# A change to a kernel

A Trainium2 kernel in raw Bass. Each change is traced through the code before it is run; then its result is given, and at the end why.

## The inputs

From the reference program:

~~~python
kernel_name = 'mk_xattn_seq_d4_seqx_r8_2c6d31'
~~~

The reference program's inputs, by name, type and shape:

~~~text
x: float32 [8, 256, 128]
ctx_768: float32 [8, 256, 96]
mask_BxS_bf0: bool [8, 256]
mask_BxS2_bf0: bool [8, 256]
L0_xattn_Wq1: float32 [128, 1024]
L0_xattn_Wk1: float32 [128, 1024]
L0_xattn_Wv1: float32 [128, 1024]
L0_xattn_Wo1: float32 [1024, 128]
L0_xattn_bo1: float32 [128]
L0_xattn_Wq2: float32 [128, 1024]
L0_xattn_Wk2: float32 [96, 1024]
L0_xattn_Wv2: float32 [96, 1024]
L0_xattn_Wo2: float32 [1024, 128]
L0_xattn_bo2: float32 [128]
L0_xattn_Wp: float32 [128, 1024]
L0_xattn_bp: float32 [1024]
L0_xattn_Wf: float32 [512, 128]
L0_xattn_bf: float32 [128]
L0_xattn_g1: float32 [128]
L0_xattn_b1: float32 [128]
L0_xattn_g2: float32 [128]
L0_xattn_b2: float32 [128]
L0_xattn_g3: float32 [128]
L0_xattn_b3: float32 [128]
L1_xattn_ln1_w: float32 [128]
L1_xattn_ln1_b: float32 [128]
L1_xattn_qkv_w: float32 [128, 384]
L1_xattn_qkv_b: float32 [384]
L1_xattn_proj_w: float32 [128, 128]
L1_xattn_proj_b: float32 [128]
L1_xattn_ln2_w: float32 [128]
L1_xattn_ln2_b: float32 [128]
L1_xattn_q_w: float32 [128, 128]
L1_xattn_q_b: float32 [128]
L1_xattn_k_w: float32 [96, 128]
L1_xattn_k_b: float32 [128]
L1_xattn_v_w: float32 [96, 128]
L1_xattn_v_b: float32 [128]
L1_xattn_out_w: float32 [128, 128]
L1_xattn_out_b: float32 [128]
L1_xattn_ln3_w: float32 [128]
L1_xattn_ln3_b: float32 [128]
L1_xattn_mlp1_w: float32 [128, 512]
L1_xattn_mlp1_b: float32 [512]
L1_xattn_mlp2_w: float32 [512, 128]
L1_xattn_mlp2_b: float32 [128]
L2_xattn_ln1_g: float32 [128]
L2_xattn_ln1_b: float32 [128]
L2_xattn_ln2_g: float32 [128]
L2_xattn_ln2_b: float32 [128]
L2_xattn_ln3_g: float32 [128]
L2_xattn_ln3_b: float32 [128]
L2_xattn_a1_wq: float32 [128, 1024]
L2_xattn_a1_wk: float32 [128, 1024]
L2_xattn_a1_wv: float32 [128, 1024]
L2_xattn_a1_wo: float32 [1024, 128]
L2_xattn_a1_bo: float32 [128]
L2_xattn_a2_wq: float32 [128, 1024]
L2_xattn_a2_wk: float32 [96, 1024]
L2_xattn_a2_wv: float32 [96, 1024]
L2_xattn_a2_wo: float32 [1024, 128]
L2_xattn_a2_bo: float32 [128]
L2_xattn_ff_w1: float32 [128, 1024]
L2_xattn_ff_b1: float32 [1024]
L2_xattn_ff_w2: float32 [512, 128]
L2_xattn_ff_b2: float32 [128]
L3_xattn_Wq: float32 [128, 128]
L3_xattn_bq: float32 [128]
L3_xattn_Wk: float32 [96, 128]
L3_xattn_bk: float32 [128]
L3_xattn_Wv: float32 [96, 128]
L3_xattn_bv: float32 [128]
L3_xattn_Wo: float32 [128, 128]
L3_xattn_bo: float32 [128]
L3_xattn_ln_g: float32 [128]
L3_xattn_ln_b: float32 [128]
L3_xattn_W1: float32 [128, 512]
L3_xattn_b1: float32 [512]
L3_xattn_W2: float32 [512, 128]
L3_xattn_b2: float32 [128]
~~~

## The kernel

This version passes the check below. Parts that the changes do not touch are left out, as marked.

~~~python
from contextlib import ExitStack
import numpy as np
import concourse.bass as bass
from concourse import mybir
F32 = mybir.dt.float32
F32R = mybir.dt.float32r
BF16 = mybir.dt.bfloat16
U8 = mybir.dt.uint8
ALU = mybir.AluOpType
ACT = mybir.ActivationFunctionType
AX = mybir.AxisListType
B, S, D, C = 8, 256, 128, 96
HEADS, DH, DS = 16, 64, 8
INNER = HEADS * DH
FF = 512
P = 128
NT = S // P
SLOTS = 2
ROUNDS = 2
TURNS = B // SLOTS // ROUNDS
EPS = 1e-5
PAIRS = HEADS // 2
PR_N, PT_N, QK_N, SM_N = 3, 2, 2, 3
BIG = -1.0e38
SMALL_SCALE = float(DS) ** -0.5
BIG_SCALE = float(DH) ** -0.5
PHASES = [(0, True, True), (0, False, True), (1, True, False), (1, False, False),
          (2, True, True), (2, False, True), (3, False, False)]
NP = len(PHASES)
BIGS = [p for p, ph in enumerate(PHASES) if ph[2]]
SMALLS = [p for p, ph in enumerate(PHASES) if not ph[2]]
PHASES = PHASES * ROUNDS
QUADS = HEADS // 4
LAYERS = 4
def rows_of(p):
    return D if PHASES[p][1] else C
def column_names():
    names = []
    for ln in range(10):
        names += [f"g{ln}", f"b{ln}"]
    for layer in range(LAYERS):
        names += [f"ffb{layer}_{j}" for j in range(8 if layer in (0, 2) else 4)]
    for p in SMALLS:
        for kind in ("qb", "qmb", "kb", "kmb"):
            names += [f"{kind}{p}_{g}" for g in range(QUADS)]
    names += ["mq", "mk", "neghalf0", "neghalf1"]
    return names
def row_names():
    names = [f"yo{p}" for p in range(NP)] + [f"fo{l}" for l in range(LAYERS)]
    for n, p in enumerate(SMALLS):
        names.insert(4 * n, f"vb{p}")
    return names
COLS = {n: i for i, n in enumerate(column_names())}
ROWS = {n: i for i, n in enumerate(row_names())}
ROW_W = (len(ROWS) + 3) // 4
class Tally:
    def __init__(self, sem, keys):
        self.sem, self.at, self.total = sem, {k: i + 1 for i, k in enumerate(keys)}, len(keys)
        assert len(self.at) == self.total
    def after(self, key, turn):
        return self.sem, turn * self.total + self.at[key]
    def last(self, keys):
        return max(keys, key=self.at.get)
Y_PARTS = 4
BLOCKS = [(p, s) for p in range(len(PHASES)) for s in range(SLOTS)]
UNITS = len(BLOCKS) * PAIRS
def unit(u):
    p, s = BLOCKS[u // PAIRS]
    return p, s, u % PAIRS
def first_unit(p, s):
    return BLOCKS.index((p, s)) * PAIRS
def big_number(p):
    return p // NP * len(BIGS) + BIGS.index(p % NP)
LN_BEFORE = {0: 0, 1: 1, 2: 3, 3: 4, 4: 6, 5: 7}
LN_FF = {0: 2, 1: 5, 2: 8, 3: 9}
def plan():
    pieces, step, ready = [], {}, {}
    def put(slot, kind, **kw):
        early = kind == "y" and PHASES[kw["p"]][2]
        piece = dict(kind=kind, slot=slot, start=slot - 2 * (Y_PARTS - 1) if early else slot, **kw)
        pieces.append(piece)
        return piece
    def normed(p, s, at, ln, source):
        x = put(at, "xn", p=p, s=s, of=source["kind"])
        h = put(at + 1, "h", s=s, ln=ln, x=x)
        return put(at + 2, "ht", s=s, h=h), at + 3
    def inputs_of(p, s, c, ht, old):
        if PHASES[p][2]:
            at = range(c, c + 4) if PHASES[p][1] else (old + 1, old + 3, old + 4, old + 5)
            for j in range(4):
                put(at[j], "v", p=p, s=s, j=j, h=ht)
            ready[p, s] = (c + 2) // 2
            return
        if PHASES[p][1]:
            order = [("q", 0, c), ("k", 0, c), ("v", 0, c + 1), ("v", 1, c + 1), ("q", 1, c + 2), ("k", 1, c + 2)]
        else:
            order = [("k", 0, old - 5), ("k", 1, old - 3), ("v", 0, old + 1), ("v", 1, old + 3),
                     ("q", 0, c), ("q", 1, c + 1)]
        for kind, j, at in order:
            put(at, kind, p=p, s=s, j=j, h=ht)
        ready[p, s] = (c + 3) // 2
    def after_phase(p, s, k):
        layer = PHASES[p][0]
        if not PHASES[p][2]:
            for g in range(QUADS):
                put(k - 13 + 4 * g, "odt", p=p, s=s, g=g)
            put(k, "oT", p=p, s=s)
            k += 1
        y = put(k, "y", p=p, s=s)
        if p % NP + 1 < NP and PHASES[p + 1][0] == layer:
            ht, c = normed(p, s, k + 1, LN_BEFORE[(p + 1) % NP], y)
            inputs_of(p + 1, s, c, ht, k)
            return
        ht, c = normed(p, s, k + 1, LN_FF[layer], y)
        if layer in (0, 2):
            gates = [put(c, "gate", layer=layer, s=s, j=j, h=ht) for j in range(2)]
            ffs = [put(c + 1 + j, "up", layer=layer, s=s, j=j, h=ht, gate=gates[j]) for j in range(2)]
            c += 3
        else:
            ffs = [put(c, "ff", layer=layer, s=s, j=j, h=ht) for j in range(2)]
            c += 2
        f = put(c, "f", p=p, s=s, layer=layer, ffs=ffs)
# ... lines 123 to 129 left out
        else:
            h = put(c + 1, "h", s=s, ln=None, x=f)
            ht, c = put(c + 2, "ht", s=s, h=h), c + 3
        inputs_of(p + 1, s, c, ht, k)
    def start(p, s, at):
        i = put(at, "in", p=p, s=s)
        ht, c = normed(p, s, at + 1, LN_BEFORE[0], i)
        inputs_of(p, s, c, ht, at)
# ... lines 138 to 140 left out
    for b, (p, s) in enumerate(BLOCKS):
# ... lines 142 to 145 left out
        after_phase(p, s, 2 * (now + 3))
    pieces.sort(key=lambda q: q["slot"])
    for n, q in enumerate(pieces):
        q["id"] = n
    return pieces, step
ORDER, STEP_OF = plan()
UNIT_AT = {i: u for u, i in STEP_OF.items()}
AUX_KINDS = ("odt", "oT", "y", "h", "gate", "up", "ff", "f", "q", "k", "v")
AUX = [q for q in ORDER if q["kind"] in AUX_KINDS]
SLOT = {}
for _q in ORDER:
    SLOT.setdefault(_q["slot"], []).append(_q)
Y_EARLY = {}
for _q in ORDER:
    if _q["kind"] == "y" and PHASES[_q["p"]][2]:
        for _part in range(Y_PARTS - 1):
            Y_EARLY.setdefault(_q["start"] + 2 * _part, []).append((_q, _part))
FIRST_STEP = min(SLOT) // 2
LAST_STEP = max(max(SLOT) // 2, STEP_OF[UNITS - 1] + 4)
def share_banks():
    used, held = [None, None], [-100, -100]
    for q in sorted(AUX, key=lambda q: (q["start"], q["kind"] == "y")):
        free = [b for b in range(2) if held[b] < q["start"]]
        assert free, q
        b = min(free, key=lambda b: used[b]["slot"] if used[b] else -100)
        q["bank"], q["before"] = b, used[b]
        used[b] = q
        if q["kind"] == "y":
            held[b] = q["slot"]
share_banks()
for _q in ORDER:
    if _q["kind"] == "ht":
        _q["h"]["ht"] = _q
def third_sum(q):
    return q["p"] % NP == NP - 1 and q.get("of", "y") == "y"
def dve_parts(q):
    k = q["kind"]
# ... lines 183 to 186 left out
    if k == "f":
        if q["p"] % NP + 1 not in LN_BEFORE:
            return ["x"]
        return ["x"] + ["st0", "st1", "mv0", "mv1", "ve"]
# ... lines 191 to 199 left out
def act_parts(q):
    k = q["kind"]
    if k == "in":
        return ["chi"]
    if k == "h":
        return ["h"]
    if k in ("gate", "ff", "q", "k"):
        return ["0", "1"]
    if k in ("v", "oT"):
        return [k]
    return []
def group_of(u):
    p, s, k = unit(u)
    return (p, s, k if PHASES[p][2] else k // 2)
GROUPS = list(dict.fromkeys(group_of(u) for u in range(UNITS)))
GROUP_END = {group_of(u): u for u in range(UNITS)}
BIG_UNITS = [u for u in range(UNITS) if PHASES[unit(u)[0]][2]]
SMALL_UNITS = [u for u in range(UNITS) if not PHASES[unit(u)[0]][2]]
HALVES = [(u, ab) for u in range(UNITS) for ab in range(2)]
BIG_HALVES = [(u, ab) for u in BIG_UNITS for ab in range(2)]
def find(kind, **kw):
    got = [q for q in ORDER if q["kind"] == kind and all(q.get(k) == v for k, v in kw.items())]
    assert len(got) == 1, (kind, kw, len(got))
    return got[0]
def build(nc, a, out):
    with ExitStack() as ctx:
        def sb(name, shape, dt=F32):
            return ctx.enter_context(nc.sbuf_tensor(name, shape, dt))
        def sem(name):
            return ctx.enter_context(nc.semaphore(name))
        qk_ring = [sb(f"qk_ring{i}", [P, 2, 2, INNER], F32R) for i in range(2)]
        wv_ring = sb("wv_ring", [P, 2, INNER], F32R)
        wo_ring = sb("wo_ring", [P, HEADS // 2, D])
        w_up = {l: sb(f"w_up{l}", [P, 2, 2 * FF if l in (0, 2) else FF], F32R) for l in range(LAYERS)}
        w_down = {l: sb(f"w_down{l}", [P, FF // P, D]) for l in range(LAYERS)}
        wq = {p: sb(f"wq{p}", [P, 2, QUADS * P], F32R) for p in SMALLS}
# ... lines 236 to 242 left out
        ident_bf = sb("ident_bf", [P, P], BF16)
        ident_r = sb("ident_r", [P, P], F32R)
        causal = sb("causal", [P, P], BF16)
        mask_rows = sb("mask_rows", [1, P], BF16)
# ... lines 247 to 280 left out
        ps_s = [ctx.enter_context(nc.psum_tensor(f"ps_s{i}", [P, NT, S], F32)) for i in range(3)]
        ps_w = ctx.enter_context(nc.psum_tensor("ps_w", [P, 2, NT, S], F32))
        ps_t = ps_w[:, 0, :, :].rearrange("p a b -> p (a b)")
        ps_q = ps_w[:, 1, :, :]
        ps_o = ctx.enter_context(nc.psum_tensor("ps_o", [P, 512], F32))
        ps_x = [ctx.enter_context(nc.psum_tensor(f"ps_x{i}", [P, 512], F32)) for i in range(2)]
        qk_dram = nc.dram_tensor("qk_scratch", [4, P, 2, 2, INNER], F32, kind="Internal").ap()
        wv_dram = nc.dram_tensor("wv_scratch", [4, P, 2, INNER], F32, kind="Internal").ap()
        CONST_OPS = 8
        SETUP_CONSTS = 7
        RESIDENT = LAYERS + len(SMALLS)
# ... lines 292 to 311 left out
        aux_ready = Tally(sem("aux_ready"), [q["id"] for q in AUX])
# ... lines 313 to 320 left out
        o_kept = Tally(sem("o_kept"), [g for g in GROUPS if PHASES[g[0]][2]])
        od_kept = Tally(sem("od_kept"), [g for g in GROUPS if not PHASES[g[0]][2]])
        dve_side = Tally(sem("dve_side"), [(q["id"], k) for q in ORDER for k in dve_parts(q)])
        pn_ready = Tally(sem("pn_ready"), BIG_HALVES)
        rstd_ready = Tally(sem("rstd_ready"),
                           [q["id"] for q in ORDER if "ve" in dve_parts(q)])
        def col(name):
            return cols[:, COLS[name]:COLS[name] + 1]
        def f32(ap):
            return ap.bitcast(F32)
        def scores_bank(u, ab):
            return ps_s[(2 * u + ab) % 3]
        def weights(u, ab):
            return pr[2 * (u % PR_N) + ab]
        def turned(u, ab):
            return pt[2 * (u % PT_N) + ab]
        def big(u):
            return u is not None and u >= 0 and PHASES[unit(u)[0]][2]
        def small(u):
            return u is not None and u >= 0 and not PHASES[unit(u)[0]][2]
        def causal_unit(u):
            p = unit(u)[0]
            return PHASES[p][0] == 1 and PHASES[p][1]
        areas = [v[0][:, 0:1024], v[0][:, 1024:2048], v[1][:, 0:1024], v[1][:, 1024:2048],
                 ot[:, :, :].rearrange("p a b -> p (a b)")[:, 0:1024],
                 ot[:, :, :].rearrange("p a b -> p (a b)")[:, 1024:2048],
                 ft[:, :, :].rearrange("p a b -> p (a b)")]
        NA = len(areas)
        def wide(ap):
            return ap.rearrange("p a b -> p (a b)")
# ... lines 351 to 355 left out
        for i in (2, 3, 0, 1):
            for k, (nm, sc) in enumerate((("wq", BIG_SCALE), ("wk", 1.0))):
                jobs.append(dict(src=a[f"{nm}{i}"], scale=sc, ring=i if k else None, first=i if not k else None,
                                 hi=qk_ring[i % 2][:, k, 0, :], lo=qk_ring[i % 2][:, k, 1, :], store=None))
            jobs.append(dict(src=a[f"wv{i}"], scale=1.0, store=i, ring=None, first=None,
                             hi=split_to[i][0], lo=split_to[i][1]))
        for l in range(LAYERS):
            jobs.append(dict(src=a[f"w_up{l}"], scale=1.0, store=None, ring=None, first=None,
                             hi=w_up[l][:, 0, :], lo=w_up[l][:, 1, :]))
        for p in SMALLS:
            for nm, w, sc in (("wq", wq, SMALL_SCALE), ("wk", wk, 1.0), ("wv", wv, 1.0)):
                jobs.append(dict(src=a[f"{nm}{p}s"], scale=sc, store=None, ring=None, first=None,
                                 hi=w[p][:, 0, :], lo=w[p][:, 1, :]))
        stores = [j for j, job in enumerate(jobs) if job["ring"] is not None or job["store"] is not None]
        late_stores = [j for j in stores if jobs[j]["ring"] in (0, 1) or jobs[j]["store"] == 0]
        stores = [j for j in stores if j not in late_stores]
        def raw(u):
            r, n = jobs[u]["src"].shape
            return areas[u % NA][0:r, 0:n]
        block = ctx.enter_context(nc.Block())
        @block.sync
        def _(sp):
# ... lines 378 to 388 left out
            def store(j):
                job = jobs[j]
                sp.wait_ge(raw_used, j + 1)
                if job["ring"] is not None:
                    i = job["ring"]
                    r = rows_of(BIGS[i])
# ... lines 395 to 401 left out
            for u, job in enumerate(jobs):
                if u >= NA:
                    while stores and stores[0] <= u - NA:
                        store(stores.pop(0))
                    sp.wait_ge(raw_used, u - NA + 1)
# ... lines 407 to 421 left out
                def load_inputs(r):
                    for s in range(SLOTS):
                        sp.wait_ge(x_taken, (turn * ROUNDS + r) * SLOTS + s + 1)
                        b = (turn * ROUNDS + r + 1) * SLOTS + s
                        sp.dma_start(x_in[s][:, :, :], a["x"][bass.ds(b, 1)].rearrange("o p t d -> (o p) t d")).then_inc(xin[s], 16)
                        sp.dma_start(c_in[s][:, :], a["c"][bass.ds(b, 1)].rearrange("o p t -> (o p) t")).then_inc(xin[s], 16)
                        sp.dma_start(m_in[s][:, :, :], a["m"][bass.ds(b, 1)]).then_inc(xin[s], 16)
# ... lines 429 to 434 left out
                        sp.wait_ge(wv_out[nxt], 32)
                        w = rows_of(BIGS[nxt])
                        sp.dma_start(f32(wv_ring[0:w, :, :]), wv_dram[nxt][0:w]).then_inc(wv_in, 16)
                        sp.wait_ge(*qk_ready.after(first_unit(p, SLOTS - 1) + PAIRS - 1, turn))
                        gi = (i + 2) % 4
                        sp.wait_ge(qk_out[i], 32)
                        sp.wait_ge(qk_out[gi], 32)
                        w = rows_of(BIGS[gi])
                        sp.dma_start(f32(qk_ring[i % 2][:, 0, :, :]), qk_dram[gi][:, 0, :, :]).then_inc(qk_in[i % 2], 16)
                        sp.dma_start(f32(qk_ring[i % 2][0:w, 1, :, :]), qk_dram[gi][0:w, 1, :, :]).then_inc(qk_in[i % 2], 16)
                        sp.wait_ge(*aux_ready.after(find("y", p=p, s=SLOTS - 1)["id"], turn))
                        sp.dma_start(wo_ring[:, :, :], a[f"wo{nxt}"]).then_inc(wo_in, 16)
                        if i == 0:
                            load_inputs(r)
                    for s in range(SLOTS):
                        sp.wait_ge(*dve_side.after((find("f", p=r * NP + NP - 1, s=s)["id"], "x"), turn))
                        b = (turn * ROUNDS + r) * SLOTS + s
                        sp.dma_start(out[bass.ds(b, 1)].rearrange("o p t d -> (o p) t d"), x3[:, :, :]).then_inc(out_done, 16)
            sp.wait_ge(out_done, 16 * (B + 1))
            for s in range(SLOTS):
                sp.wait_ge(xin[s], 48 * (ROUNDS * TURNS + 1))
            sp.wait_ge(qk_in[0], 32 * (2 * ROUNDS * TURNS) + 16)
            sp.wait_ge(qk_in[1], 32 * (2 * ROUNDS * TURNS) + 16)
            sp.wait_ge(wv_in, 16 * (4 * ROUNDS * TURNS + 1))
            sp.wait_ge(wo_in, 16 * (4 * ROUNDS * TURNS + 1))
        @block.tensor
        def _(pe):
            def three(o, w_hi, w_lo, m_hi, m_lo, start=True, stop=True):
                pe.matmul(o, w_hi, m_lo, start=start, stop=False)
                pe.matmul(o, w_lo, m_hi, start=False, stop=False)
                return pe.matmul(o, w_hi, m_hi, start=False, stop=stop)
            pe.wait_ge(const_in, 16 * SETUP_CONSTS)
            pe.wait_ge(raw_used, len(jobs))
            pe.wait_ge(const_done, CONST_OPS)
            with pe.Fori(0, TURNS) as turn:
                def source(q):
                    p, s = q["p"], q["s"]
                    if q["kind"] == "q" or PHASES[p][1]:
                        return ht[s], D
                    return ct[s], C
                def source_made(q):
                    p, s = q["p"], q["s"]
                    if q["kind"] == "q" or PHASES[p][1]:
                        return q["h"]["id"], "lo"
                    return find("in", p=p // NP * NP, s=s)["id"], "clo"
                def await_inputs(q, sources=True):
                    kind, before = q["kind"], q["before"]
                    by_dve, by_act = [], []
                    if before is not None:
                        if before["kind"] == "h":
                            by_dve.append((before["ht"]["id"], "lo"))
                        elif before["kind"] in ("y", "f"):
                            by_dve.append((before["id"], "x"))
                        elif before["kind"] in ("up", "q", "k", "odt"):
                            by_dve.append((before["id"], dve_parts(before)[-1]))
                        else:
                            by_act.append((before["id"], act_parts(before)[-1]))
                    if sources:
                        if kind == "h":
                            by_dve.append((q["x"]["id"], "x" if q["ln"] is None else "xn1"))
                        elif kind in ("gate", "up", "ff"):
                            by_dve.append((q["h"]["id"], "lo"))
                        elif kind == "f":
                            for one in q["ffs"]:
                                if one["kind"] == "up":
                                    by_dve.append((one["id"], "1"))
                                else:
                                    by_act.append((one["id"], "1"))
                        elif kind == "oT":
                            by_dve.append((find("odt", p=q["p"], s=q["s"], g=QUADS - 1)["id"], "oq"))
                        elif kind == "y":
                            by_act.append((find("oT", p=q["p"], s=q["s"])["id"], "oT"))
                        elif kind in ("q", "k", "v"):
                            by_dve.append(source_made(q))
                    if by_dve:
                        pe.wait_ge(*dve_side.after(dve_side.last(by_dve), turn))
                    if by_act:
                        pe.wait_ge(*act_side.after(act_side.last(by_act), turn))
                def bias_row(o, name, stop=True):
                    i = ROWS[name]
                    r = 32 * (i % 4)
                    return pe.matmul(o, ones[r:r + 1, :], rows[r:r + 1, i // 4, :], start=False, stop=stop)
                def out_projection(q, part):
                    p, s = q["p"], q["s"]
                    groups = [g for g in GROUPS if g[:2] == (p, s)]
                    start, end = (len(groups) * k // Y_PARTS for k in (part, part + 1))
                    if part == 0:
                        await_inputs(q, sources=False)
                        pe.wait_ge(wo_in, turn * 64 * ROUNDS + 16 * (big_number(p) + 1))
                    pe.wait_ge(*o_kept.after(groups[end - 1], turn))
                    w = wo_ring
                    for t in range(NT):
                        o = ps_x[q["bank"]][:, t * D:(t + 1) * D]
                        for g in range(start, end):
                            last = pe.matmul(o, ot[:, g, t * P:(t + 1) * P], w[:, g, :],
                                             start=(g == 0 and t == 0), stop=False)
                        if part == Y_PARTS - 1:
                            last = bias_row(o, f"yo{p % NP}", stop=(t == NT - 1))
                    return last
                def piece(q):
                    kind, s = q["kind"], q["s"]
                    if kind not in AUX_KINDS:
                        return
                    if kind == "y" and PHASES[q["p"]][2]:
                        out_projection(q, Y_PARTS - 1).then_inc(aux_ready.sem, 1)
                        return
                    await_inputs(q)
                    bank = ps_x[q["bank"]]
                    if kind == "y":
                        pe.wait_ge(resident_in, 16 * RESIDENT)
                        for t in range(NT):
                            o = bank[:, t * D:(t + 1) * D]
                            pe.matmul(o, ots[:, t * P:(t + 1) * P], wo[q["p"] % NP][:, :], start=True, stop=False)
                            last = bias_row(o, f"yo{q['p'] % NP}")
                    elif kind == "odt":
                        pe.wait_ge(*od_kept.after((q["p"], s, q["g"]), turn))
                        for t in range(NT):
                            last = pe.transpose(bank[:, t * P:(t + 1) * P], od[:, t * P:(t + 1) * P], ident[:, :])
                    elif kind == "oT":
                        for t in range(NT):
                            last = pe.transpose(bank[:, t * P:(t + 1) * P], oq[:, t, :], ident[:, :])
                    elif kind == "h":
                        src = x[s] if q["ln"] is None else xn
                        for t in range(NT):
                            last = pe.transpose(bank[:, t * P:(t + 1) * P], src[:, t, :], ident[:, :])
                    elif kind in ("gate", "up", "ff"):
                        l, j = q["layer"], q["j"]
                        c0 = 2 * j + (4 if kind == "gate" else 0)
                        for k in range(2):
                            c = c0 + k
                            last = three(bank[:, k * S:(k + 1) * S], w_up[l][:, 0, c * P:(c + 1) * P],
                                         w_up[l][:, 1, c * P:(c + 1) * P], ht[s][:, 0, :], ht[s][:, 1, :])
                    elif kind == "f":
                        l = q["layer"]
                        pe.wait_ge(resident_in, 16 * RESIDENT)
                        for t in range(NT):
                            o = bank[:, t * D:(t + 1) * D]
                            for j in range(FF // P):
                                pe.matmul(o, ft[:, j, t * P:(t + 1) * P], w_down[l][:, j, :], start=(j == 0), stop=False)
                            last = bias_row(o, f"fo{l}")
                    elif kind in ("q", "k"):
                        src, r = source(q)
                        p, j = q["p"], q["j"]
                        w = (wq if kind == "q" else wk)[p % NP]
                        for k in range(2):
                            g = 2 * j + k
                            o = bank[:, k * S:(k + 1) * S]
                            masked = kind == "k" and PHASES[p][0] == 1
                            last = three(o, w[0:r, 0, g * P:(g + 1) * P], w[0:r, 1, g * P:(g + 1) * P],
                                         src[0:r, 0, :], src[0:r, 1, :], stop=not masked)
                            if masked:
                                last = pe.matmul(o, mask_rows[:, :], mask[s][:, p % NP - 2, :], start=False, stop=True)
                    elif kind == "v":
                        src, r = source(q)
# ... lines 589 to 595 left out
                        else:
                            t = j
                            pe.matmul(bank[:, :], ones_bf[:, :], pads[:, :], start=True, stop=False)
                            o = bank[:, :].rearrange("p (h e) -> p h e", e=32)[:, :, 0:DS]
                            three(o, src[0:r, 0, t * P:(t + 1) * P], src[0:r, 1, t * P:(t + 1) * P],
                                  wv[p % NP][0:r, 0, :].rearrange("p (h e) -> p h e", e=DS),
                                  wv[p % NP][0:r, 1, :].rearrange("p (h e) -> p h e", e=DS), start=False, stop=False)
                            i = ROWS[f"vb{p % NP}"]
                            rr = 32 * (i % 4)
                            last = pe.matmul(o, ones[rr:rr + 1, :], rows[rr:rr + 1, i // 4, :].rearrange("p (h e) -> p h e", e=DS),
                                             start=False, stop=True)
                    last.then_inc(aux_ready.sem, 1)
                def project(u):
# ... lines 609 to 627 left out
                def scores(u):
                    if u >= 1:
                        pe.wait_ge(*exp_ready.after((u - 1, 0), turn))
                    pe.wait_ge(*qk_kept.after(u, turn))
                    both = qk[BIG_UNITS.index(u) % QK_N]
                    for t in range(NT):
                        for ab in range(2):
                            r = 64 * ab
                            last = pe.matmul(scores_bank(u, ab)[:, t, :], both[r:r + 64, 0, t * P:(t + 1) * P],
                                             both[r:r + 64, 1, :], start=True, stop=True)
                    last.then_inc(s_ready.sem, 1)
                def score_rows(u, i):
# ... lines 640 to 649 left out
                    for t in range(NT):
                        w = P * (t + 1) if causal_unit(u) else S
                        for ab in range(2):
                            r = 64 * (k % 2) + 32 * ab
                            last = pe.matmul(ps_w[:, ab, t, 0:w], qs[s][r:r + 32, g, t * P:(t + 1) * P],
                                             ks[s][r:r + 32, g, 0:w], start=True, stop=not causal_unit(u))
                        if causal_unit(u):
                            for ab in range(2):
                                last = pe.matmul(ps_w[:, ab, t, t * P:(t + 1) * P], ident_bf[:, :], causal[:, :],
                                                 start=False, stop=True)
                    last.then_inc(r_ready.sem, 1)
                def score_columns(u):
# ... lines 662 to 666 left out
                    for kt in range(NT):
                        q0 = P if causal_unit(u) and kt == 1 else 0
                        for ab in range(2):
                            r = 64 * (k % 2) + 32 * ab
                            pe.matmul(banks[ab][:, kt * S:kt * S + S - q0], ks[s][r:r + 32, g, kt * P:(kt + 1) * P],
                                      qs[s][r:r + 32, g, q0:S], start=(kt == 0), stop=False)
                    if causal_unit(u):
                        for ab in range(2):
                            o = banks[ab].rearrange("p (n c) -> p n c", c=S)[:, :, 0:P]
                            pe.matmul(o, causal[:, :], ident_bf[:, :].unsqueeze(1).to_broadcast([P, NT, P]),
                                      start=False, stop=False)
                    pe.wait_ge(*shift_ready.after(u, turn))
                    for ab in range(2):
                        for t in range(NT):
                            shift = negshift[:, u % SM_N, ab, t:t + 1].to_broadcast([P, P])
                            if causal_unit(u) and t == 0:
                                o, one = banks[ab][:, 0:P], ident_r[:, :]
                            elif causal_unit(u):
                                o = banks[ab][:, P:3 * P].rearrange("p (n c) -> p n c", c=P)
                                one = ident_r[:, :].unsqueeze(1).to_broadcast([P, NT, P])
                            else:
                                o = banks[ab].rearrange("p (n c) -> p n c", c=S)[:, :, t * P:(t + 1) * P]
                                one = ident_r[:, :].unsqueeze(1).to_broadcast([P, NT, P])
                            last = pe.matmul(o, shift, one, start=False, stop=(t == NT - 1))
                    last.then_inc(s_ready.sem, 1)
                def turn_p(u, ab, i):
                    pe.wait_ge(*pn_ready.after((u, ab), turn))
                    if ab == 1:
                        if small(UNIT_AT.get(i)):
                            pe.wait_ge(*shift_ready.after(UNIT_AT[i], turn))
                        pe.wait_ge(*pt_ready.after((u, 0), turn))
                    else:
                        if small(UNIT_AT.get(i - 1)):
                            pe.wait_ge(*shift_ready.after(UNIT_AT[i - 1], turn))
                        elif small(u - 1):
                            pe.wait_ge(*shift_ready.after(u - 1, turn))
                        if big(u - 1):
                            pe.wait_ge(*pt_ready.after((u - 1, 1), turn))
                    for k in range(NT):
                        for t in range(NT):
                            at = k * S + t * P
                            last = pe.transpose(ps_t[:, at:at + P], weights(u, ab)[:, t, k * P:(k + 1) * P], ident[:, :])
                    last.then_inc(tr_ready.sem, 1)
                def await_output_bank(g):
                    n = GROUPS.index(g)
                    if n == 0:
                        return
                    kept = o_kept if PHASES[GROUPS[n - 1][0]][2] else od_kept
                    pe.wait_ge(*kept.after(GROUPS[n - 1], turn))
                def output(u):
                    p, s, pair = unit(u)
                    pe.wait_ge(*pt_ready.after((u, 1), turn))
                    if pair in (0, 4):
                        pe.wait_ge(*act_side.after((find("v", p=p, s=s, j=1 + pair // 2)["id"], "v"), turn))
                    await_output_bank(group_of(u))
                    for k in range(NT):
                        for ab in range(2):
                            h, r = 2 * pair + ab, 64 * ab
                            last = pe.matmul(ps_o[r:r + 64, 0:S], v[s][:, k * INNER + h * DH:k * INNER + (h + 1) * DH],
                                             turned(u, ab)[:, k * S:(k + 1) * S], start=(k == 0), stop=(k == NT - 1))
                    last.then_inc(o_ready.sem, 1)
                def output_quad(u):
                    p, s, pair = unit(u)
                    if pair % 2 == 0:
                        return
                    pe.wait_ge(*exp_ready.after((u, 1), turn))
                    if pair == 1:
                        pe.wait_ge(*act_side.after((find("v", p=p, s=s, j=1)["id"], "v"), turn))
                    await_output_bank(group_of(u))
                    for k in range(NT):
                        q0 = P if causal_unit(u) and k == 1 else 0
                        for e in range(4):
                            h = 4 * (pair // 2) + e
                            mov = wide(weights(u - 1 + e // 2, e % 2)[:, :, :])[:, k * S:k * S + S - q0]
                            last = pe.matmul(ps_o[32 * e:32 * e + 32, q0:S], v[s][:, k * 512 + h * 32:k * 512 + (h + 1) * 32],
                                             mov, start=(k == 0), stop=(k == NT - 1))
                    last.then_inc(o_ready.sem, 1)
                def side_work(slot):
                    for q in SLOT.get(slot, []):
                        piece(q)
                    for q, part in Y_EARLY.get(slot, []):
                        out_projection(q, part)
                for i in range(FIRST_STEP, LAST_STEP + 1):
                    now, one, two, three_ago = (UNIT_AT.get(i - k) for k in range(4))
                    if small(one):
                        score_columns(one)
                    if big(two):
                        turn_p(two, 0, i)
                    if big(now):
                        scores(now)
                    elif small(now):
                        score_rows(now, i)
                    side_work(2 * i)
                    if big(two):
                        turn_p(two, 1, i)
                    if big(UNIT_AT.get(i + 1)):
                        project(UNIT_AT[i + 1])
                    if big(three_ago):
                        output(three_ago)
                    if small(two):
                        output_quad(two)
                    side_work(2 * i + 1)
        @block.scalar
        def _(act):
            for j, job in enumerate(jobs):
                r, n = job["src"].shape
                act.wait_ge(raw_in[j % NA], 16 * (j // NA + 1))
                if job["store"] == 1:
                    act.wait_ge(wv_out[2], 32)
                if job["first"] in (0, 1):
                    act.wait_ge(qk_out[job["first"] + 2], 32)
                act.activation(job["hi"][0:r, :], raw(j), ACT.Copy, scale=job["scale"]).then_inc(split_hi, 1)
            with act.Fori(0, TURNS) as turn:
                def piece(q):
                    kind, s = q["kind"], q["s"]
                    if kind == "in":
                        act.wait_ge(xin[s], turn * 48 * ROUNDS + 48 * (q["p"] // NP + 1))
                        act.activation(ct[s][:, 0, :], c_in[s][:, :], ACT.Copy).then_inc(act_side.sem, 1)
                    if kind not in AUX_KINDS or not act_parts(q):
                        return
                    act.wait_ge(*aux_ready.after(q["id"], turn))
                    bank, tmp = ps_x[q["bank"]], side[q["bank"]]
                    if kind == "h":
                        if q["ln"] is None:
                            act.activation(tmp[:, 0:S], bank[:, 0:S], ACT.Copy).then_inc(act_side.sem, 1)
                        else:
                            act.activation(tmp[:, 0:S], bank[:, 0:S], ACT.Identity, bias=col(f"b{q['ln']}"),
                                           scale=col(f"g{q['ln']}")).then_inc(act_side.sem, 1)
                    elif kind in ("gate", "ff"):
                        l, j = q["layer"], q["j"]
                        b0 = 2 * j + (4 if kind == "gate" else 0)
                        for k in range(2):
                            act.activation(ft[:, 2 * j + k, :], bank[:, k * S:(k + 1) * S], ACT.Gelu,
# ... lines 800 to 815 left out
                def await_weights(u, ab):
                    if big(u - PR_N):
                        act.wait_ge(*tr_ready.after((u - PR_N, ab), turn))
                    elif u >= PR_N:
                        act.wait_ge(*o_ready.after(group_of(u - PR_N), turn))
                def exps(u, ab):
                    act.wait_ge(*max_ready.after((u, ab), turn))
                    if u >= PR_N:
                        await_weights(u, ab)
                    for t in range(NT):
                        last = act.activation(weights(u, ab)[:, t, :], scores_bank(u, ab)[:, t, :], ACT.Exp,
                                              bias=negmax[:, u % SM_N, ab, t:t + 1],
                                              accum_out=den[:, u % SM_N, ab, t:t + 1])
                    last.then_inc(exp_ready.sem, 1)
                def exps_turned(u, ab):
                    act.wait_ge(*s_ready.after(u, turn))
                    if u >= PR_N:
                        await_weights(u, ab)
                    n = 3 * P if causal_unit(u) else NT * S
                    act.activation(wide(weights(u, ab)[:, :, :])[:, 0:n], wide(scores_bank(u, ab)[:, :, :])[:, 0:n],
                                   ACT.Exp).then_inc(exp_ready.sem, 1)
                def keep_od(u):
                    p, s, k = unit(u)
                    if k % 2 == 0:
                        return
                    g = group_of(u)
                    act.wait_ge(*o_ready.after(g, turn))
                    n = SMALL_UNITS.index(u) // 2
                    if n > 0:
                        before = group_of(SMALL_UNITS[2 * n - 1])
                        act.wait_ge(*aux_ready.after(find("odt", p=before[0], s=before[1], g=before[2])["id"], turn))
                    act.activation(od[:, :], ps_o[:, 0:S], ACT.Copy).then_inc(od_kept.sem, 1)
                def keep_qk(u):
                    act.wait_ge(*qk_ready.after(u, turn))
                    n = BIG_UNITS.index(u)
                    if n >= QK_N:
                        act.wait_ge(*s_ready.after(BIG_UNITS[n - QK_N], turn))
                    act.activation(qk[n % QK_N][:, :, :], ps_q[:, :, :], ACT.Copy).then_inc(qk_kept.sem, 1)
                for i in range(FIRST_STEP, LAST_STEP + 1):
                    now, one, after = UNIT_AT.get(i), UNIT_AT.get(i - 1), UNIT_AT.get(i + 1)
                    if small(UNIT_AT.get(i - 3)):
                        keep_od(UNIT_AT[i - 3])
                    if small(one):
                        exps_turned(one, 0)
# ... lines 860 to 871 left out
        def _(dve):
            count = [0]
            def const(ins):
                count[0] += 1
                ins.then_inc(const_done, 1)
            dve.wait_ge(const_in, 16 * SETUP_CONSTS)
            const(dve.tensor_copy(ident_bf[:, :], ident[:, :]))
            const(dve.tensor_copy(ident_r[:, :], ident[:, :]))
            const(dve.tensor_copy(causal[:, :], xn[:, 0, :]))
            const(dve.tensor_copy(mask_rows[:, :], xn[0:1, 1, :]))
# ... lines 882 to 895 left out
            with dve.Fori(0, TURNS) as turn:
                def tick(ins):
                    ins.then_inc(dve_side.sem, 1)
                def norm_stats(q):
                    src = x3 if q["kind"] == "y" and third_sum(q) else x[q["s"]]
                    dve.wait_ge(*dve_side.after((q["id"], "mask" if q["kind"] == "in" else "x"), turn))
                    for t in range(NT):
# ... lines 903 to 907 left out
                    dve.wait_ge(*dve_side.after((q["id"], "mv1"), turn))
                    tick(dve.tensor_scalar(ve[:, :], mv[:, :, 1], EPS, None, ALU.add))
                    if q["kind"] == "in":
                        dve.wait_ge(*dve_side.after((q["id"], "ve"), turn))
                        dve.sem_inc(x_taken, 1)
                def piece(q):
                    kind, s = q["kind"], q["s"]
                    if kind == "xn":
                        before = [o for o in ORDER[:ORDER.index(q)] if o["s"] == s and "ve" in dve_parts(o)][-1]
                        dve.wait_ge(*rstd_ready.after(before["id"], turn))
                        src = x3 if third_sum(q) else x[s]
                        for t in range(NT):
# ... lines 920 to 923 left out
                    elif kind == "in":
# ... lines 925 to 929 left out
                        tick(dve.tensor_tensor(ct[s][:, 1, :], c_in[s][:, :], f32(ct[s][:, 0, :]), ALU.subtract))
                        tick(dve.tensor_scalar(mask[s][:, :, :], m_in[s][:, :, :], BIG, None, ALU.mult))
                        norm_stats(q)
                    elif kind == "y":
# ... lines 934 to 957 left out
                    elif kind == "up":
                        l, j = q["layer"], q["j"]
                        dve.wait_ge(*act_side.after((q["gate"]["id"], "1"), turn))
                        dve.wait_ge(*aux_ready.after(q["id"], turn))
                        for k in range(2):
                            c = 2 * j + k
                            tick(dve.scalar_tensor_tensor(out=ft[:, c, :], in0=ps_x[q["bank"]][:, k * S:(k + 1) * S],
                                                          scalar=col(f"ffb{l}_{c}"), in1=ft[:, c, :],
                                                          op0=ALU.add, op1=ALU.mult))
                    elif kind == "odt":
# ... lines 968 to 970 left out
                        if q["g"] == 0:
                            before = [o for o in ORDER[:ORDER.index(q)] if o["kind"] == "oT"]
                            if before:
                                dve.wait_ge(*aux_ready.after(before[-1]["id"], turn))
                        dve.wait_ge(*dve_side.after((q["id"], "over"), turn))
                        o = oq[:, :, 32 * q["g"]:32 * q["g"] + 32].rearrange("p t (h e) -> p t h e", e=DS)
# ... lines 977 to 983 left out
                            tick(dve.scalar_tensor_tensor(out=dst[:, g, :], in0=ps_x[q["bank"]][:, k * S:(k + 1) * S],
                                                          scalar=col(f"{kind}b{q['p'] % NP}_{g}"),
                                                          in1=side[q["bank"]][:, k * S:(k + 1) * S],
                                                          op0=ALU.add, op1=ALU.subtract))
                def row_max(u, ab):
                    dve.wait_ge(*s_ready.after(u, turn))
                    dve.tensor_reduce(negmax[:, u % SM_N, ab, :], scores_bank(u, ab)[:, :, :], AX.X, ALU.max,
                                      negate=True).then_inc(max_ready.sem, 1)
                def pair_max(u):
                    p = unit(u)[0]
                    dve.wait_ge(*r_ready.after(u, turn))
                    neg, rawneg = negshift[:, u % SM_N, :, :], raw_negmax[:, u % SM_N, :, :]
                    if PHASES[p][0] != 1:
                        dve.tensor_reduce(neg, ps_w[:, :, :, :], AX.X, ALU.max, negate=True).then_inc(shift_ready.sem, 1)
                        return
                    if PHASES[p][1]:
                        dve.tensor_reduce(rawneg[:, :, 0:1], ps_w[:, :, 0:1, 0:P], AX.X, ALU.max, negate=True)
                        dve.tensor_reduce(rawneg[:, :, 1:2], ps_w[:, :, 1:2, :], AX.X, ALU.max,
                                          negate=True).then_inc(raw_max.sem, 1)
                    else:
                        dve.tensor_reduce(rawneg, ps_w[:, :, :, :], AX.X, ALU.max, negate=True).then_inc(raw_max.sem, 1)
                    dve.wait_ge(*raw_max.after(u, turn))
                    dve.tensor_scalar(neg, rawneg, 8.0, 0.125, ALU.mult, ALU.mult).then_inc(shift_ready.sem, 1)
                def over_sum(u):
                    dve.wait_ge(*exp_ready.after((u, 1), turn))
                    dve.reciprocal(rden[:, u % SM_N, :, :], den[:, u % SM_N, :, :]).then_inc(rden_ready.sem, 1)
                def keep_pt(u, ab):
                    dve.wait_ge(*tr_ready.after((u, ab), turn))
                    dve.tensor_copy(turned(u, ab)[:, :], ps_t).then_inc(pt_ready.sem, 1)
                def keep_output(u):
                    dve.wait_ge(*o_ready.after(group_of(u), turn))
                    dve.tensor_copy(ot[:, group_of(u)[2], :], ps_o[:, 0:S]).then_inc(o_kept.sem, 1)
                for i in range(FIRST_STEP, LAST_STEP + 1):
                    now, one, two, four_ago = (UNIT_AT.get(i - k) for k in (0, 1, 2, 4))
                    if big(four_ago):
                        keep_output(four_ago)
# ... lines 1020 to 1036 left out
        def _(pool):
            pool.wait_ge(const_in, 16 * SETUP_CONSTS)
            neghalf = cols[:, COLS["neghalf0"]:COLS["neghalf0"] + NT]
            with pool.Fori(0, TURNS) as turn:
                def normalise(u, ab):
                    pool.wait_ge(*rden_ready.after(u, turn))
                    w, over_den = weights(u, ab), rden[:, u % SM_N, ab, :]
                    pool.tensor_tensor(w[:, :, :], w[:, :, :], over_den.unsqueeze(2).to_broadcast([P, NT, S]),
                                       ALU.mult).then_inc(pn_ready.sem, 1)
                def piece(q):
                    if "ve" in dve_parts(q):
                        pool.wait_ge(*dve_side.after((q["id"], "ve"), turn))
                        pool.tensor_tensor(rstd[:, :], ve[:, :], neghalf, ALU.pow).then_inc(rstd_ready.sem, 1)
                for i in range(FIRST_STEP, LAST_STEP + 1):
                    for half in range(2):
                        if big(UNIT_AT.get(i - 1)):
                            normalise(UNIT_AT[i - 1], half)
                        for q in SLOT.get(2 * i + half, []):
                            piece(q)
def stacked(w, order):
    r = w.shape[0]
    o = np.zeros((r, HEADS, 32), w.dtype)
    for at in order:
        o[:, :, at:at + DS] = w.reshape(r, HEADS, DS)
    return np.ascontiguousarray(o.reshape(r, HEADS * 32))
def layout(i):
# ... lines 1063 to 1081 left out
    Q_ALL, K_ALL, Q_LO, K_LO = (0, 8, 16), (0, 8, 16), (16,), (8,)
    cols = np.zeros((P, len(COLS)), np.float32)
    rows = np.zeros((P, ROW_W, D), np.float32)
    def put_row(name, w):
        rows[32 * (ROWS[name] % 4), ROWS[name] // 4, :] = w
# ... lines 1087 to 1089 left out
        for kind, w, places in (("qb", bq, Q_ALL), ("qmb", bq, Q_LO), ("kb", bk, K_ALL), ("kmb", bk, K_LO)):
# ... lines 1091 to 1098 left out
    for n in range(10):
        cols[:, COLS[f"g{n}"]] = f[lns[n]]
        cols[:, COLS[f"b{n}"]] = f[lnb[n]]
    ff = [(L0 + "Wp", L0 + "bp", L0 + "Wf", L0 + "bf"), (L1 + "mlp1_w", L1 + "mlp1_b", L1 + "mlp2_w", L1 + "mlp2_b"),
          (L2 + "ff_w1", L2 + "ff_b1", L2 + "ff_w2", L2 + "ff_b2"), (L3 + "W1", L3 + "b1", L3 + "W2", L3 + "b2")]
    for l, (w1, b1, w2, b2) in enumerate(ff):
# ... lines 1105 to 1132 left out
def kernel(**inputs):
    import concourse.bacc as bacc
    from concourse.bass_utils import run_bass_kernel_spmd
    arrays = {f"in_{k}": w for k, w in layout(inputs).items()}
    nc = bacc.Bacc("TRN2", target_bir_lowering=False, num_devices=1)
    aps = {k[3:]: nc.dram_tensor(k, w.shape, mybir.dt.from_np(w.dtype), kind="ExternalInput").ap()
           for k, w in arrays.items()}
    out = nc.dram_tensor("out_0", (B, P, NT, D), F32, kind="ExternalOutput").ap()
    build(nc, aps, out)
    r = run_bass_kernel_spmd(nc, [arrays], core_ids=[0])
    y = r.results[0]["out_0"]
    return np.ascontiguousarray(y.transpose(0, 2, 1, 3)).reshape(B, S, D)
~~~

## The check

Each version is built for the chip and then run in the instruction-level simulator with its race detector on. The run must end, and the outputs must be finite and agree with the reference within bounds. A version can fail by a data race, a semaphore race, a deadlock, NaN or inf, wrong values, a read of memory that it has not written, or a refusal by the build. The simulator fills memory that was never written with NaN and refuses most reads of bytes that still belong to an earlier tile.

## Change 1, to the kernel above

~~~diff
--- before.py
+++ after.py
@@ -62,6 +62,8 @@
     def last(self, keys):
         return max(keys, key=self.at.get)
 Y_PARTS = 4
+WAITING = {"h": 5, "gate": 5, "ff": 5, "f": 5, "q": 3, "k": 3}
+STEADY = 2
 BLOCKS = [(p, s) for p in range(len(PHASES)) for s in range(SLOTS)]
 UNITS = len(BLOCKS) * PAIRS
 def unit(u):
@@ -477,10 +479,13 @@
                     if q["kind"] == "q" or PHASES[p][1]:
                         return q["h"]["id"], "lo"
                     return find("in", p=p // NP * NP, s=s)["id"], "clo"
-                def await_inputs(q, sources=True):
+                def stream(bank, n):
+                    for _ in range(n):
+                        pe.matmul(bank, ident_r[:, :], w_up[0][:, 0, 0:512], start=True, stop=True)
+                def await_inputs(q, bank=True, sources=True):
                     kind, before = q["kind"], q["before"]
                     by_dve, by_act = [], []
-                    if before is not None:
+                    if bank and before is not None:
                         if before["kind"] == "h":
                             by_dve.append((before["ht"]["id"], "lo"))
                         elif before["kind"] in ("y", "f"):
@@ -538,8 +543,13 @@
                     if kind == "y" and PHASES[q["p"]][2]:
                         out_projection(q, Y_PARTS - 1).then_inc(aux_ready.sem, 1)
                         return
-                    await_inputs(q)
                     bank = ps_x[q["bank"]]
+                    if q["slot"] // 2 in UNIT_AT or kind not in WAITING or q["before"] is None:
+                        await_inputs(q)
+                    else:
+                        await_inputs(q, sources=False)
+                        stream(bank[:, :], WAITING[kind])
+                        await_inputs(q, bank=False)
                     if kind == "y":
                         pe.wait_ge(resident_in, 16 * RESIDENT)
                         for t in range(NT):
@@ -728,11 +738,13 @@
                 def output_quad(u):
                     p, s, pair = unit(u)
                     if pair % 2 == 0:
+                        await_output_bank(group_of(u))
+                        stream(ps_o[:, :], STEADY)
                         return
+                    stream(ps_o[:, :], STEADY)
                     pe.wait_ge(*exp_ready.after((u, 1), turn))
                     if pair == 1:
                         pe.wait_ge(*act_side.after((find("v", p=p, s=s, j=1)["id"], "v"), turn))
-                    await_output_bank(group_of(u))
                     for k in range(NT):
                         q0 = P if causal_unit(u) and k == 1 else 0
                         for e in range(4):
~~~

### Trace

1. The diff, in order.
 - Constants `WAITING` (h, gate, ff, f: 5; q, k: 3) and `STEADY = 2`.
 - New `stream(bank, n)`: n matmuls with `ident_r` stationary and `w_up[0][:, 0, 0:512]` moving, start and stop set, no increment.
 - `await_inputs` gains `bank=True`, which gates the wait for the previous user of the `ps_x` bank.
 - `piece`: outside unit steps, for kinds in `WAITING` with a `before`, it waits for the bank, streams into `ps_x`, then waits for the sources.
 - `output_quad`: even pairs now wait through `await_output_bank` and stream into `ps_o`. Odd pairs stream into `ps_o` with no wait, and their `await_output_bank` is gone.

2. Operand legality of `stream`. `ident_r` is `[P, P]` F32R and the moving slice is `[P, 512]` F32R, from `w_up[0]` of shape `[P, 2, 1024]`. The output is `[P,512]` F32, 2048 bytes per partition, exactly one bank, both for `ps_o` and for `ps_x[i]`. The Trainium skill's page on PSUM allows at most 512 output columns in one bank. K = 128 and M = 128. Both dtypes match, and `three` already feeds `w_up` to the array as F32R.

3. Who writes these operands? `ident_r` comes from `const(dve.tensor_copy(ident_r[:, :], ident[:, :]))`. PE passes `pe.wait_ge(const_done, CONST_OPS)` and `pe.wait_ge(raw_used, len(jobs))` before the loop. `w_up[0]` hi is written by the scalar job of `w_up0`, before the loop. The staging `areas` alias `v`, `ot` and `ft`, not `w_up`, and the SP reloads inside the loop touch `qk_ring`, `wv_ring`, `wo_ring`, `x_in`, `c_in` and `m_in`. The DVE code behind `raw_used` is left out, but the `up` pieces of layer 0 read the same bytes under the same waits. The values are finite weights.

4. Does the split wait leave the `ps_x` bank unprotected while streaming? `await_inputs(q, sources=False)` keeps the whole `before` branch: `("lo")` of the ht after an h, `"x"` after y or f, the last DVE part after up, q, k, odt, and the last ACT part otherwise. Formerly `last(...)` took the larger of bank and source ticks. Could the bank tick alone be short? For before = h, ACT reads the bank into `side` and ht "lo" is made downstream of that copy. For before = gate or ff, the two `act.activation` calls are the readers and "1" is the second. For q and k, the final `scalar_tensor_tensor` reads `ps_x` and is the last part by the printed loop, though `dve_parts` is partly left out. The stream therefore starts after the readers named there.

5. Can an early y own the bank during a stream? `share_banks` sets `held[b] = q["slot"]` and requires `held[b] < q["start"]`. For a y with slot 40, start is 34 and the parts are issued in slots 34, 36, 38 and 40; another piece may take that bank only from slot 41. A piece and a y that both start in slot 34 sort with y last, and `side_work` issues `piece(q)` before `out_projection(q, part)`. Issue order matches bank order. PE matmuls start and complete in program order, by the TensorE page, so stream and piece do not cross.

6. Does a stream leave bits that spoil the real accumulation? It sets the bits in every column. The next user begins with a start: h uses transposes; gate and ff use `three` with start; f uses `start=(j == 0)` for each t; q and k use start for each half. A second half's start clears the bits of a half that is already finished, as before. Every column read, 0:256 or 0:512, is rewritten. Columns 256:512 under h or f hold stream data, and the printed h reader takes `bank[:, 0:S]`.

7. `ps_o`, odd pair, no wait in front of the stream. Who might still be reading? Groups of small units are `k // 2`, so pairs 0 and 1 share a group, and the even unit has already waited for the previous group. Units of a block are taken one after another, so between the even and the odd call PE issues no other `ps_o` write; `output(three_ago)` for a big unit would have to fall between them. At the odd call `three_ago` is the even unit, which is small. No reader can exist, since `keep_od` waits for `o_ready`, which the odd unit itself raises later.

8. The bits in `ps_o`: `start=(k == 0)` writes columns 0:256 of partitions 32e..32e+31, and k = 1 adds (causal: 128:256). Each e is its own quadrant, so each clears its own bits. `keep_od` reads `ps_o[:, 0:S]` only.

9. The moved wait now comes one step earlier. Can it deadlock? Take a small block with N = its last step + 1. `k = 2 * (now + 3)` must use now = N, since a y at 2(last+3) would wait for an output that PE issues later in that same step; the assignment itself is left out. Group g's odd unit is at step N−7+2g, its `output_quad` in PE step N−5+2g, and `keep_od` is ACT's first work in step N−4+2g. The next even unit, N−6+2g, reaches `output_quad` in PE step N−4+2g. `keep_od` needs `o_ready` (PE, previous step) and the odt of g−1 in slot 2N−11+4g, PE step N−6+2g. Both are already issued. Moreover odt g sits in slot 2N−7+4g, the second half of that same PE step, and waits for the same `od_kept`. The new wait is thus no earlier than one PE already meets in that step's tail, and no increment stands between them inside `output_quad`.

10. Big to small is tighter: the kept copy is DVE's, at `four_ago`. Let j be the last big step and the first small unit be at j+1+g. The new wait is in PE step j+3+g, and `keep_output` is DVE's first work in step j+4. With g = 0, PE in step j+3 would block before `side_work(2i+1)`, on which DVE's step j+3 may depend. Is g = 0 reached?
 - Phase 5 to 6: from (5,0) with end N, k = 2N+6, xn 2N+7, h 2N+8, ht 2N+9, gates 2N+10, up 2N+11 and 2N+12, f 2N+13, h 2N+14, ht 2N+15, c = 2N+16. `ready = (c + 3) // 2` = N+9. (5,1) occupies N..N+7, so j = N+7 and the first small unit is at N+9: g = 1.
 - Phase 1 to 2: the layer norm adds one slot, c = 2N+17, ready = N+10: g = 2. The call is in the left-out part of `after_phase`, but `h` with an ln needs its xn.

11. With g = 1, the wait is in PE step j+4 and `keep_output` is DVE's first item in that step, needing `o_ready` from PE step j+3. The y of (5,1) has slot 2(j+4), so `out_projection` already waits for `o_kept` of the eighth group in the first half of that PE step, before `output_quad`. The wait finds its count met. The lines turning `ready` into a start step are left out.

12. Small to big: `output` keeps its own `await_output_bank`. A turn's group 0 is big, so n == 0 never meets a `ps_o` stream. No semaphore gains an incrementer, so tallies hold. The keyword call in `out_projection` still means sources=False under the new signature.

13. Weighing. No certain fault appears. The riskiest access is the unguarded `stream(ps_o[:, :], STEADY)` of the odd pair, closed by `await_output_bank(group_of(u))` in the even pair of the same group. The remaining doubt is a deadlock at big to small, closed by `ready[p, s] = (c + 3) // 2` leaving a step free and by the y wait in the same step. The forecast is a pass.

Verdict before the run: it passes the check (chance of passing: 87 in 100).

### Result

The version passed the check. It also gave the right result on a Trainium2 chip.

## Why change 1 passed

A near version failed with a data race:

~~~text
PsumBankConflict: PSUM bank conflict (core 0): PE WRITE(ps_x0) and the earlier DVE READ(ps_x0) both use PSUM bank 6, partitions 0-31, and nothing orders them: the earlier instruction is DVE instruction #1685 and engine PE is only synchronized with DVE instructions through #1684.
Prior Instruction I-21858 : DVE TensorTensor wait:S[aux_ready]>=R[DVE_tmp_21855] out=[dt.float32@x3_set:[[256, 128], [1, 256]]] in=[dt.float32@ps_x0_set:[[512, 128], [1, 256]], dt.float32@x1_set:[[256, 128], [1, 256]]] op=AluOpType.add  update:S[dve_side]++1
[cut]
~~~

From that version to this one:

~~~diff
--- before.py
+++ after.py
@@ -545,5 +545,5 @@
                         return
                     bank = ps_x[q["bank"]]
-                    if q["slot"] // 2 in UNIT_AT or kind not in WAITING:
+                    if q["slot"] // 2 in UNIT_AT or kind not in WAITING or q["before"] is None:
                         await_inputs(q)
                     else:
~~~

The easiest place to break is the first user of each `ps_x` bank in a turn. For it `q["before"]` is `None`, so for a kind in `WAITING` `await_inputs(q, sources=False)` emits no wait and `stream` could write the bank at once. In the second of the two turns, the previous turn's last reader may still be at work there.

The clause `or q["before"] is None` sends such a piece to `await_inputs(q)` with no stream. Its source wait is a `dve_side` count of the new turn. DVE issues that producer after the old turn's reads, and its queue is strict FIFO by the TensorE skill page.

The near version lacks only that clause. Its message has PE writing `ps_x0` in bank 6 while DVE #1685 reads it, with PE synchronized through #1684. The reader adds `ps_x0` to `x1` into `x3`. That is likely the last `f` of the previous turn, with s = 1; the message does not name the piece. The need to order two engines on one bank and quadrant comes from the PSUM skill page and the message.

For the other pieces the `before` branch of `await_inputs` precedes the stream. In `ps_o` the even pair's `await_output_bank(group_of(u))` precedes both streams of the group.

The trace in hindsight. The forecast was right, but no step decided the deciding place. Step 4 covers pieces with a predecessor, and step 12 looks at the turn boundary for `ps_o` alone. Neither asks what orders a `ps_x` stream when `before` is `None`; step 1 merely repeats "with a `before`". Step 13 ranks the odd pair's `ps_o` stream as riskiest, while the near run failed on `ps_x0`.

Step 9 is false in "no earlier than one PE already meets in that step's tail": `output_quad(two)` is issued before `side_work(2 * i + 1)`, so the new wait comes first. Its slot numbers recount correctly, as do those of steps 10 and 11.

Steps 7, 9, 10 and 11 rest on step assignments that are left out. The pass settles the deadlock doubt of steps 9 to 11.

To carry over. When a write is moved ahead of a piece's source wait, check the first user of each bank in a loop turn: with no recorded predecessor, the source wait may be all that orders it after the previous turn's last reader.
